# A change to a kernel

A Trainium2 kernel in Tile for eight cores. Each change is traced through the code before it is run; then its result is given, and at the end why.

## The inputs

From the reference program:

~~~python
kernel_name = 'mk_audio_tower_d1_tok_audfeat256_r4_5776eb'
~~~

The reference program's inputs, by name, type and shape, before any split over the cores:

~~~text
x: bfloat16 [8, 750, 64]
L0_tok_w_real: bfloat16 [64, 64, 16]
L0_tok_w_imag: bfloat16 [64, 64, 16]
L0_tok_phases: bfloat16 [16]
L0_attn_W_ih_0: bfloat16 [256, 64]
L0_attn_W_hh_0: bfloat16 [256, 256]
L0_attn_b_ih_0: bfloat16 [256]
L0_attn_b_hh_0: bfloat16 [256]
L0_attn_W_ih_1: bfloat16 [256, 256]
L0_attn_W_hh_1: bfloat16 [256, 256]
L0_attn_b_ih_1: bfloat16 [256]
L0_attn_b_hh_1: bfloat16 [256]
L0_attn_fc_w: bfloat16 [64, 256]
L0_attn_fc_b: bfloat16 [64]
L0_ffn_w1s: bfloat16 [255, 64]
L0_ffn_b1s: bfloat16 [255]
L0_ffn_w2s: bfloat16 [255, 64, 64]
L0_ffn_b2s: bfloat16 [255, 64]
~~~

## The kernel

This version passes the check below.

~~~python
import itertools
import concourse.bass as bass
import concourse.tile as tile
from concourse import mybir
from concourse.masks import make_identity
F32, BF, F16, I32 = mybir.dt.float32, mybir.dt.bfloat16, mybir.dt.float16, mybir.dt.int32
A = mybir.AluOpType
AF = mybir.ActivationFunctionType
AX = mybir.AxisListType
ET = mybir.EngineType
L, C, CP = 12, 62, 63
WARM = 14
TOL = 2.0 ** -9
NT = 6
PIECES = ((0, 2), (2, 4), (4, 5), (5, 6))
def input_shard_spec():
    return {"x": (("core_a", "core_b", "hbm"), None, None)}
def kernel(tc, ins, outs):
    nc = tc.nc
    out = outs[0]
    g = lambda n: ins["L0_" + n][tuple(slice(None) for _ in ins["L0_" + n].shape)]
    x = ins["x"][:, :, :]
    mm = nc.tensor.matmul
    with tc.sbuf_pool(name="const", bufs=1) as cp:
        T = lambda shape, dt, name: cp.tile(shape, dt, name=name)
        idb = T([128, 128], BF, "idb")
        idh = T([128, 128], F16, "idh")
        I2 = T([128, 64], F16, "I2")
        warm = T([128, 512], BF, "warm")
        xx = T([128, 832], BF, "xx")
        xe = T([128, 384], BF, "xe")
        xT = T([128, NT, 132], BF, "xT")
        ph = T([128, 16], BF, "ph")
        off = T([128, 1], F32, "off")
        w2 = T([128, 64, 16], BF, "w2")
        w2r = T([128, 16, 64], BF, "w2r")
        wT = T([128, 8, 128], F16, "wT")
        Wst = T([128, 3, 2, 256], BF, "Wst")
        WT = T([128, 3, 2, 256], BF, "WT")
        U0s = T([128, 2, 64], BF, "U0s")
        U0 = T([66, 256], BF, "U0")
        b1 = T([128, 256], BF, "b1")
        fcs = T([64, 256], BF, "fcs")
        fcT = T([128, 2, 64], BF, "fcT")
        fcb = T([128, 64], BF, "fcb")
        w1s = T([128, 2, 64], BF, "w1s")
        w1T = T([128, 256], BF, "w1T")
        fb1 = T([128, 2], BF, "fb1")
        pb1 = T([128, 2], F32, "pb1")
        nb1 = T([128, 1], F32, "nb1")
        fb2 = T([128, 2, 64], BF, "fb2")
        W2 = [T([128, 4 << e, 64], BF, f"W2_{e}") for e in range(5)]
        W2t = T([128, 4, 64], BF, "W2t")
        ones = T([128, 128], BF, "ones")
        onec = T([128, 1], BF, "onec")
        eps = T([128, 1], F32, "eps")
        Pm = T([128, 256], BF, "Pm")
        Jm = T([128, 127], BF, "Jm")
        Iq = T([128, 2, 256], BF, "Iq")
        Sel = T([128, 2, 35], BF, "Sel")
        cur = [T([128, 2, 64], F16, f"cur{i}") for i in range(2)]
        cur2 = [T([128, 2, 64], F16, f"curb{i}") for i in range(2)]
        h = T([128, NT, 64], F32, "h")
        h2 = T([128, NT, 64], F32, "h2")
        zT = T([66, NT, 128], F16, "zT")
        zT2 = T([66, NT, 128], F16, "zT2")
        H0 = T([128, L, 2, CP], F16, "H0")
        H1 = T([128, 2, NT, 128], F16, "H1")
        Esv = T([128, 2, 2, C], F16, "Esv")
        res = T([128, NT, 64], BF, "res")
        ev = [T([128, 8, (b - a) * 64], BF, f"ev{a}") for a, b in PIECES]
        flag = T([1, 1], I32, "flag")
        mv = T([128, NT, 2], F32, "mv")
        rs = T([128, NT], F32, "rs")
        nm = T([128, NT], F32, "nm")
        z2 = T([128, NT, 64], F32, "z2")
        zz = T([128, NT, 128], F16, "zz")
        zzT = T([128, NT, 128], F16, "zzT")
        ccT = T([128, NT, 128], BF, "ccT")
        ab = T([128, NT, 256], F32, "ab")
        gl = T([128, NT, 256], F32, "gl")
        zd = T([128, NT, 128], F16, "zd")
        PmR = T([128, 5, 128], BF, "PmR")
        GG = T([128, NT, 35], F32, "GG")
        GT = T([128, NT, 2, 128], BF, "GT")
        Ak = [T([128, 5, 128], F16, f"Ak{i}") for i in range(2)]
        Y = [T([128, 35, 64], BF, f"Y{i}") for i in range(2)]
        YU = [T([128, 8, 64], BF, f"YU{i}") for i in range(2)]
        nc.vector.memset(warm[:], 0.0)
        nc.vector.memset(off[0:64], 0.25)
        nc.vector.memset(off[64:128], 0.5)
        nc.vector.memset(xe[:], 0.0)
        nc.vector.memset(xT[:, :, 62:64], 0.0)
        nc.vector.memset(xT[:, :, 126:132], 0.0)
        nc.vector.memset(b1[:], 0.0)
        nc.vector.memset(fcb[:], 0.0)
        nc.vector.memset(fb1[:], 0.0)
        nc.vector.memset(w1s[:, 1, :], 0.0)
        nc.vector.memset(fb2[:, 1, :], 0.0)
        make_identity(nc, idb[:])
        xd = lambda o, dims: bass.AP(tensor=x.tensor, offset=o, ap=dims)
        row = lambda n: g(n).unsqueeze(0)
        load = nc.sync.dma_start
        load(out=ph[:], in_=g("tok_phases").partition_broadcast(128))
        load(out=w2[0:64], in_=g("tok_w_real"))
        load(out=w2[64:128], in_=g("tok_w_imag"))
        for b in range(2):
            load(out=xx[62 * b:62 * b + 62, :], in_=xd(64 * b, [[768, 62], [1, 832]]))
        for b in range(2):
            w = 384 - 64 * b
            load(out=xe[b:b + 1, 0:w], in_=xd((744 + b) * 64, [[w, 1], [1, w]]))
        load(out=U0s[:], in_=g("attn_W_ih_0").rearrange("(m p) k -> p m k", p=128))
        for i, n in enumerate(("W_hh_0", "W_ih_1", "W_hh_1")):
            load(out=Wst[:, i], in_=g("attn_" + n).rearrange("(m p) k -> p m k", p=128))
        load(out=U0[64:65, :], in_=row("attn_b_ih_0"))
        load(out=U0[65:66, :], in_=row("attn_b_hh_0"))
        load(out=b1[0:1, :], in_=row("attn_b_ih_1"))
        load(out=b1[1:2, :], in_=row("attn_b_hh_1"))
        load(out=fcs[:], in_=g("attn_fc_w")[:, :])
        load(out=fcb[0:1, :], in_=row("attn_fc_b"))
        load(out=w1s[:, 0], in_=g("ffn_w1s")[0:128, :])
        load(out=w1s[0:127, 1], in_=g("ffn_w1s")[128:255, :])
        load(out=fb1[:, 0:1], in_=g("ffn_b1s")[0:128].unsqueeze(1))
        load(out=fb1[0:127, 1:2], in_=g("ffn_b1s")[128:255].unsqueeze(1))
        w2s = g("ffn_w2s")
        for hh in range(2):
            pt = slice(64 * hh, 64 * hh + 64)
            for q, a, n in ((0, 0, 1), (1, 1 + hh, 1), (2, 3 + 2 * hh, 2)):
                load(out=W2t[pt, q:q + n], in_=w2s[a:a + n].rearrange("f d o -> d f o"))
        load(out=fb2[:, 0], in_=g("ffn_b2s")[0:128, :])
        load(out=fb2[0:127, 1], in_=g("ffn_b2s")[128:255, :])
        for e in range(5):
            n = 2 ** e
            base = 8 * n - 1
            for hh in range(2):
                v = w2s[base + hh * 4 * n:base + (hh + 1) * 4 * n].rearrange("f d o -> d f o")
                load(out=W2[e][hh * 64:hh * 64 + 64], in_=v)
        def constants():
            nc.gpsimd.memset(zT[64:66, :, :], 1.0)
            nc.gpsimd.memset(eps[:], 1e-5)
            nc.gpsimd.memset(ones[:], 1.0)
            nc.gpsimd.memset(H0[:, L - 1, :, 0:1], 0.0)
            nc.gpsimd.memset(H1[:].rearrange("p k i (b c) -> p (k i b) c", b=2)[:, :, 62:64], 0.0)
            nc.gpsimd.memset(onec[:], 1.0)
        def path_constants():
            nc.gpsimd.memset(Iq[:], 0.0)
            for q in range(2):
                nc.gpsimd.tensor_copy(Iq[:, q, 128 * q:128 * q + 128], idb[:])
            nc.gpsimd.memset(Pm[:, 0:1], 0.0)
            nc.gpsimd.memset(Pm[:, 255:256], -1.0)
            nc.gpsimd.tensor_tensor(Jm[:], idb[:, 0:127], idb[:, 127:128].to_broadcast([128, 127]), A.subtract)
            for lv in range(7):
                n = 2 ** lv
                ch = Pm[:, 2 * n - 1:4 * n - 1].rearrange("p (n s) -> p n s", s=2)
                par = Pm[:, n - 1:2 * n - 1]
                nc.gpsimd.tensor_tensor(ch[:, :, 0], par, idb[:, n - 1:2 * n - 1], A.subtract)
                nc.gpsimd.tensor_tensor(ch[:, :, 1], par, Jm[:, n - 1:2 * n - 1], A.add)
            for hh in range(2):
                half = slice(64 * hh, 64 * hh + 64)
                nc.gpsimd.tensor_copy(PmR[:, 0:4, half], Pm[:, 7 + 4 * hh:11 + 4 * hh].unsqueeze(2).to_broadcast([128, 4, 64]))
                nc.gpsimd.tensor_copy(PmR[:, 4:5, half], Pm[:, 1 + hh:2 + hh].unsqueeze(2).to_broadcast([128, 1, 64]))
        def newton_rstd(r, var, pool, w):
            v = pool.tile([128, w], F32, name="nv", tag=f"nw{w}", bufs=3)
            a = pool.tile([128, w], F32, name="na", tag=f"nb{w}", bufs=3)
            yield nc.vector.tensor_scalar(v[:], var, 1e-5, 0.5, A.add, A.mult)
            yield nc.vector.tensor_scalar(r.bitcast(I32), v[:].bitcast(I32), -0.5, 1593272584.0, A.mult, A.add)
            for c in (1.50087896, 1.50000057):
                yield nc.vector.tensor_tensor(a[:], r, r, A.mult)
                yield nc.vector.tensor_tensor(a[:], a[:], v[:], A.mult)
                yield nc.vector.scalar_tensor_tensor(r, a[:], c, r, A.subtract, A.mult)
        with tc.psum_pool(name="pre", bufs=2, reuse_waits="tile") as pre, tc.sbuf_pool(name="sp", bufs=1) as sp:
            ptile = lambda shape, dt, name: pre.tile(shape, dt, name=name, tag="pre", bufs=2)
            slot = lambda j: (j + 1) % NT
            p1 = tc.psum_pool(name="p1", bufs=1, reuse_waits="tile")
            pp = p1.__enter__()
            with tc.manual_schedule(engines={ET.PE, ET.Activation, ET.DVE, ET.Pool}):
                ttile = lambda shape, dt, name: pp.tile(shape, dt, name=name, tag="t", bufs=2)
                pw = [pp.tile([128, 4, 64], F32, name="pw", tag="pw", bufs=2) for _ in range(2)]
                phcs = {}
                pwm = ttile([128, 512], F32, "pwm")
                def dummy(n):
                    for _ in range(n):
                        mm(pwm[:], lhsT=warm[:, 0:128], rhs=warm[:], start=True, stop=True)
                dummy(8)
                INV, MAGIC = 0.15915494309189535, 12582912.0
                u = sp.tile([128, 16], F32, name="u")
                kf = sp.tile([128, 16], F32, name="kf")
                cs = sp.tile([128, 16], F32, name="cs")
                chl = sp.tile([128, 2, 16], F16, name="chl")
                Dg = sp.tile([128, 2, 16, 64], F16, name="Dg")
                nc.vector.tensor_copy(idh[:], idb[:])
                nc.vector.tensor_tensor(I2[:], idb[:, 0:64], idb[:, 64:128], A.add)
                nc.vector.tensor_scalar(u[:], ph[:], INV, off[:], A.mult, A.add)
                nc.vector.tensor_scalar(kf[:], u[:], MAGIC, MAGIC, A.add, A.subtract)
                nc.vector.tensor_sub(u[:], u[:], kf[:])
                nc.scalar.activation(cs[:], u[:], AF.Sin, scale=6.2831850)
                nc.scalar.preload_act_table(AF.Sqrt)
                for q in range(2):
                    nc.scalar.copy(w2r[:, 8 * q:8 * q + 8], w2[:, :, 8 * q:8 * q + 8].rearrange("p c k -> p k c"))
                def diag(eng, hl, q):
                    k = slice(8 * q, 8 * q + 8)
                    eng.tensor_tensor(Dg[:, hl, k], I2[:].unsqueeze(1).to_broadcast([128, 8, 64]),
                                      chl[:, hl, k].unsqueeze(2).to_broadcast([128, 8, 64]), A.mult)
                px = ttile([128, NT, 128], BF, "px")
                for r in range(NT):
                    nc.tensor.transpose(px[:, r, 0:124], xx[0:124, 128 * r:128 * r + 128], idb[0:124, 0:124])
                pe = ptile([128, 3, 128], BF, "pe")
                for r in range(3):
                    nc.tensor.transpose(pe[:, r], xe[:, 128 * r:128 * r + 128], idb[:])
                def xput(copy, r0, r1):
                    copy(xT[:, r0:r1, 0:128].rearrange("p r (b c) -> p r b c", b=2)[:, :, :, 0:62],
                         px[:, r0:r1, 0:124].rearrange("p r (b c) -> p r b c", b=2))
                nc.vector.tensor_copy(chl[:, 0], cs[:])
                nc.vector.tensor_sub(chl[:, 1], cs[:], chl[:, 0])
                diag(nc.gpsimd, 1, 1)
                diag(nc.vector, 0, 0)
                diag(nc.vector, 1, 0)
                diag(nc.vector, 0, 1)
                xput(nc.scalar.copy, 0, 3)
                xput(nc.vector.tensor_copy, 3, 6)
                nc.vector.tensor_copy(xT[:, 0:3, 0:128].rearrange("p r (b c) -> p r b c", b=2)[:, :, :, 62:63],
                                      pe[:, :, 0:2].unsqueeze(3))
                constants()
                def wtrans(i, copy=None):
                    pwt = ttile([128, 2, 256], BF, "pwt")
                    for k in range(2):
                        for m in range(2):
                            nc.tensor.transpose(pwt[:, k, m * 128:m * 128 + 128], Wst[:, i, m, k * 128:k * 128 + 128], idb[:])
                    if copy is None:
                        return lambda: nc.vector.tensor_copy(WT[:, i], pwt[:])
                    copy(WT[:, i], pwt[:])
                for q in range(2):
                    for t in range(2):
                        for m in range(4):
                            k = 8 * q + 2 * m + t
                            for hl in range(2):
                                mm(pw[q][64 * t:64 * t + 64, m], lhsT=w2r[:, k], rhs=Dg[:, hl, k],
                                   start=(m == 0 and hl == 0), stop=(hl == 1), skip_group_check=True)
                    ms = slice(4 * q, 4 * q + 4)
                    nc.scalar.copy(wT[:, ms, 0:64], pw[q][:])
                    nc.vector.tensor_sub(wT[:, ms, 64:128], pw[q][:], wT[:, ms, 0:64])
                pu = ptile([64, 256], BF, "pu")
                for m in range(2):
                    nc.tensor.transpose(pu[:, m * 128:m * 128 + 128], U0s[:, m], idb[:])
                nc.scalar.copy(U0[0:64, :], pu[:])
                wtrans(0, nc.scalar.copy)
                wtrans(1, nc.vector.tensor_copy)
                mv1 = sp.tile([128, NT, 2], F32, name="mv1")
                rs1 = sp.tile([128, NT], F32, name="rs1")
                st1 = sp.tile([128, NT, 6], F32, name="st1")
                xc = sp.tile([128, NT, 64], F32, name="xc")
                z1 = sp.tile([128, NT, 64], F16, name="z1")
                def conv(j, m0=0, m1=8):
                    v = slot(j)
                    if m0 == 0:
                        pool, tag = (pre, "pre") if v == 4 else (pp, "pw" if v == 1 else "phc")
                        phcs[v] = pool.tile([128, 64], F32, name="phc", tag=tag, bufs=2)
                    for m in range(m0, m1):
                        d, r = divmod(j + m, 6)
                        for hl in range(2):
                            mm(phcs[v][:], lhsT=xT[:, r, d:d + 128], rhs=wT[:, m, 64 * hl:64 * hl + 64],
                               start=(m == 0 and hl == 0), stop=(m == 7 and hl == 1))
                def bn(v):
                    yield nc.vector.bn_stats(out=st1[:, v], in_=phcs[v][:])
                    yield nc.vector.bn_aggr(out=mv1[:, v], in_=st1[:, v])
                def keep(v):
                    nc.vector.tensor_copy(h[:, v], phcs[v][:])
                def scale(v):
                    nc.vector.tensor_scalar(z1[:, v], h[:, v], mv1[:, v, 0:1], rs1[:, v:v + 1], A.subtract, A.mult)
                def root(v):
                    nc.scalar.activation(rs1[:, v:v + 1], mv1[:, v, 1:2], AF.Sqrt, bias=eps[:])
                def inverse(v):
                    nc.vector.reciprocal(rs1[:, v:v + 1], rs1[:, v:v + 1])
                def zput(a, b):
                    pz = ptile([64, 3, 128], F16, "pz")
                    for v in range(a, b):
                        nc.tensor.transpose(pz[:, v - a], z1[:, v], idh[:])
                    nc.vector.tensor_copy(zT[0:64, a:b, :], pz[:, 0:b - a])
                def newton(mvj, r, eng):
                    v = sp.tile([128, 1], F32, name="nv", tag="nv1", bufs=3)
                    a = sp.tile([128, 1], F32, name="na", tag="na1", bufs=3)
                    yield eng.tensor_scalar(v[:], mvj[:, 1:2], 1e-5, 0.5, A.add, A.mult)
                    yield eng.tensor_scalar(r.bitcast(I32), v[:].bitcast(I32), -0.5, 1593272584.0, A.mult, A.add)
                    for c in (1.50087896, 1.50000057):
                        yield eng.tensor_scalar(a[:], v[:], r, r, A.mult, A.mult)
                        yield eng.tensor_scalar(r, a[:], c, r, A.subtract, A.mult)
                def run(*gens):
                    gens = list(gens)
                    while gens:
                        gens = [x for x in gens if next(x, None) is not None]
                conv(5)
                conv(0)
                conv(1)
                run(bn(0))
                root(0)
                b1s, b2s = bn(1), bn(2)
                keep(0)
                run(b1s)
                root(1)
                nc.scalar.preload_act_table(AF.Gelu)
                inverse(0)
                keep(1)
                next(b2s)
                scale(0)
                inverse(1)
                next(b2s)
                scale(1)
                run(newton(mv1[:, 2], rs1[:, 2:3], nc.gpsimd))
                conv(2)
                copy2 = wtrans(2)
                zput(0, 1)
                conv(3, 0, 4)
                copy2()
                keep(2)
                n3 = itertools.chain(bn(3), newton_rstd(rs1[:, 3:4], mv1[:, 3, 1:2], sp, 1))
                run(itertools.islice(n3, 2))
                keep(3)
            def fc_weights():
                pf = ptile([128, 2, 64], BF, "pf")
                for k in range(2):
                    nc.tensor.transpose(pf[:, k], fcs[:, k * 128:k * 128 + 128], idb[0:64, 0:64])
                nc.vector.tensor_copy(fcT[:], pf[:])
            def w1_weights():
                p1 = ptile([64, 256], BF, "p1t")
                for m in range(2):
                    nc.tensor.transpose(p1[:, m * 128:m * 128 + 128], w1s[:, m], idb[:])
                nc.vector.tensor_copy(w1T[0:64, :], p1[:])
                nc.vector.tensor_copy(w1T[64:128, :], p1[:])
            def late_weights():
                nc.vector.memset(nb1[:], -3.0e38)
                nc.vector.tensor_copy(pb1[:], fb1[:])
                nc.vector.tensor_scalar(nb1[0:127], fb1[0:127, 0:1], -1.0, None, A.mult)
                for q in range(2):
                    for b, a, w in ((1, 1, 1), (2, 3, 2)):
                        nc.vector.tensor_tensor(Sel[:, q, b:b + w], Iq[:, q, a:a + w], Iq[:, q, a + w:a + 2 * w], A.add)
                    nc.vector.tensor_copy(Sel[:, q, 0:1], Iq[:, q, 0:1])
                    for e in range(5):
                        w = 2 ** e
                        with nc.allow_low_precision("sums of zeros and a one"):
                            nc.vector.tensor_reduce(Sel[:, q, 3 + w:3 + 2 * w], Iq[:, q, 8 * w - 1:16 * w - 1].rearrange("p (m q) -> p q m", q=w),
                                                    AX.X, A.add)
            def zv(l):
                return zT[:, slot(l // 2), 64 * (l % 2):64 * (l % 2) + C]
            def h1(l, k=slice(None)):
                if l < 0:
                    return H1[:, k, NT - 1, 63:63 + C]
                return H1[:, k, l // 2, 64 * (l % 2):64 * (l % 2) + C]
            def h0(l, k):
                return H0[:, l, k, 1:1 + C] if l >= 0 else H0[:, L - 1, k, 0:C]
            class Steps:
                def __init__(self, pool):
                    self.pool, self.p0, self.p1 = pool, {}, {}
                def u0(self, i, l, last=False):
                    ps = self.p0[i] = self.pool.tile([128, 2, C], F32, name="ps0", tag="t", bufs=2)
                    for m in range(2):
                        mm(ps[:, m], lhsT=U0[:, m * 128:m * 128 + 128], rhs=zv(l), start=(m == 0), stop=(last and m == 1), skip_group_check=True)
                def hh0(self, i, l):
                    for k in range(2):
                        for m in range(2):
                            mm(self.p0[i][:, m], lhsT=WT[:, 0, k, m * 128:m * 128 + 128], rhs=h0(l - 1, k), start=False, stop=(k == 1), skip_group_check=True)
                def tanh0(self, i, l):
                    nc.scalar.activation(H0[:, l, :, 1:1 + C], self.p0.pop(i)[:], AF.Tanh)
                def b1(self, i):
                    ps = self.p1[i] = self.pool.tile([128, 2, C], F32, name="ps1", tag="pw", bufs=2)
                    for m in range(2):
                        mm(ps[:, m], lhsT=b1[:, m * 128:m * 128 + 128], rhs=ones[:, 0:C], start=(m == 0), stop=False, skip_group_check=True)
                def ih1(self, i, l, last=False):
                    for k in range(2):
                        for m in range(2):
                            mm(self.p1[i][:, m], lhsT=WT[:, 1, k, m * 128:m * 128 + 128], rhs=h0(l, k), start=False, stop=(last and k == 1), skip_group_check=True)
                def hh1(self, i, l):
                    for k in range(2):
                        for m in range(2):
                            mm(self.p1[i][:, m], lhsT=WT[:, 2, k, m * 128:m * 128 + 128], rhs=h1(l - 1, k), start=False, stop=(k == 1), skip_group_check=True)
                def tanh1(self, i, l):
                    nc.scalar.activation(h1(l), self.p1.pop(i)[:], AF.Tanh)
            def fc(j):
                po = ptile([128, 64], F32, "po")
                for k in range(2):
                    mm(po[:], lhsT=H1[:, k, j], rhs=fcT[:, k], start=(k == 0), stop=False)
                mm(po[:], lhsT=ones[:], rhs=fcb[:], start=False, stop=True)
                yield nc.vector.tensor_add(h2[:, j], h[:, slot(j)], po[:])
                st = sp.tile([128, 6], F32, name="bnst", tag="bnst", bufs=6)
                yield nc.vector.bn_stats(out=st[:], in_=h2[:, j])
                yield nc.vector.bn_aggr(out=mv[:, j], in_=st[:])
            def normal(j):
                for dst in (zz[:, j, 0:64], z2[:, j]):
                    yield nc.vector.tensor_scalar(dst, h2[:, j], mv[:, j, 0:1], rs[:, j:j + 1], A.subtract, A.mult)
                yield low(j) or True
            def touch(pool, weights):
                pw = pool.tile([1, 4], F32, name="touch", tag="phc", bufs=2)
                for w in weights:
                    mm(pw[:], lhsT=onec[:], rhs=w[:, 0:4, 0], start=True, stop=True)
            def batch(a, b):
                v, w, r = sp.tile([128, b - a], F32, name="bv"), sp.tile([128, b - a], F32, name="bw"), rs[:, a:b]
                p = nc.gpsimd
                p.tensor_scalar(v[:], mv[:, a:b, 1], 1e-5, 0.5, A.add, A.mult)
                p.tensor_scalar(r.bitcast(I32), v[:].bitcast(I32), -0.5, 1593272584.0, A.mult, A.add)
                for c in (1.50087896, 1.50000057):
                    p.tensor_tensor(w[:], r, r, A.mult)
                    p.tensor_tensor(w[:], w[:], v[:], A.mult)
                    p.tensor_scalar(w[:], w[:], c, None, A.subtract)
                    p.tensor_tensor(r, w[:], r, A.mult)
                p.tensor_scalar(w[:], r, -1.0, None, A.mult)
                p.tensor_tensor(nm[:, a:b], mv[:, a:b, 0], w[:], A.mult)
            def shift(j, eng):
                eng.tensor_scalar(nm[:, j:j + 1], mv[:, j, 0:1], rs[:, j:j + 1], -1.0, A.mult, A.mult)
            def normal_act(j):
                for dst in (zz[:, j, 0:64], z2[:, j]):
                    nc.scalar.activation(dst, h2[:, j], AF.Identity, bias=nm[:, j:j + 1], scale=rs[:, j:j + 1])
            def low(j):
                nc.vector.tensor_sub(zz[:, j, 64:128], z2[:, j], zz[:, j, 0:64])
            def ztr(j, eng=nc.scalar.copy):
                pz = ptile([128, 128], F16, "pz2")
                nc.tensor.transpose(pz[:], zz[:, j], idh[:])
                eng(zzT[:, j], pz[:])
                for hh in range(2):
                    eng(zd[64 * hh:64 * hh + 64, j], pz[0:64])
            def score(j):
                pS = ptile([128, 2, 128], F32, "pS")
                for q in range(2):
                    mm(pS[:, q], lhsT=w1T[:, 128 * q:128 * q + 128], rhs=zzT[:, j], start=(q == 0), stop=(q == 1), skip_group_check=True)
                nc.vector.tensor_scalar(ccT[:, j], pS[:, 0], nb1[:], None, A.is_gt)
                return pS
            def magnitude(j, pS, q):
                nc.scalar.activation(ab[:, j, 128 * q:128 * q + 128], pS[:, q], AF.Abs, bias=pb1[:, q:q + 1])
            def gelu(j):
                nc.scalar.activation(gl[:, j], ab[:, j], AF.Gelu)
            def scored(j):
                pS = score(j)
                for q in range(2):
                    magnitude(j, pS, q)
                gelu(j)
            def masked(j, a, b, pool, tag="pa"):
                pa = pool.tile([128, 4, 128], F32, name="pa", tag=tag, bufs=2)
                for s in range(a, b):
                    mm(pa[:, s - a], lhsT=PmR[:, s], rhs=ccT[:, j], start=(s == a), stop=(s == b - 1), skip_group_check=True)
                nc.vector.scalar_tensor_tensor(Ak[j % 2][:, a:b], pa[:, 0:b - a], -0.5,
                                               zd[:, j].unsqueeze(1).to_broadcast([128, b - a, 128]), A.is_gt, A.mult)
            def onpath(j):
                pq = ptile([128, 2, 128], F32, "pq")
                for q in range(2):
                    mm(pq[:, q], lhsT=Pm[:, 128 * q:128 * q + 128], rhs=ccT[:, j], start=(q == 0), stop=(q == 1), skip_group_check=True)
                return pq
            def gated(j, pq):
                nc.vector.scalar_tensor_tensor(GT[:, j].rearrange("p q t -> p (q t)"), pq[:].rearrange("p q t -> p (q t)"), -0.5, gl[:, j],
                                               A.is_gt, A.mult)
            def gates(j):
                pgg = ptile([128, 35], F32, "pgg")
                for q in range(2):
                    mm(pgg[:], lhsT=GT[:, j, q], rhs=Sel[:, q], start=(q == 0), stop=(q == 1))
                nc.scalar.copy(GG[:, j], pgg[:])
            def ysum(j, py):
                for q in range(2):
                    mm(py[:, j], lhsT=GT[:, j, q], rhs=fb2[:, q], start=(j == 0 and q == 0), stop=False, skip_group_check=True)
                for src, n in ((YU[j % 2], 4 if j < NT - 1 else 8), (Y[j % 2][:, 19:35], 0 if j < NT - 1 else 16)):
                    for q in range(n):
                        mm(py[:, j], lhsT=idb[:], rhs=src[:, q], start=False, stop=False, skip_group_check=True)
                nc.vector.tensor_add(res[:, j], h2[:, j], py[:, j])
            class Experts:
                def __init__(self, j, pool, fill):
                    self.j, self.pool, self.fill, self.pt = j, pool, fill, None
                def bank(self):
                    return self.pool.tile([128, 8, 64], F32, name="pt", tag="pt", bufs=3)
                def slip(self, k):
                    for fn in self.fill.get(k, ()):
                        fn()
                def gate(self, pt, q0, w):
                    j = self.j
                    nc.vector.tensor_tensor(Y[j % 2][:, q0:q0 + w], pt[:, 0:w], GG[:, j, q0:q0 + w].unsqueeze(2).to_broadcast([128, w, 64]), A.mult)
                def upper(self):
                    Aj = Ak[self.j % 2]
                    self.top, self.mid = self.bank(), self.bank()
                    mm(self.top[:, 0:4], lhsT=Aj[:, 4], rhs=W2t[:], start=True, stop=True)
                    self.slip(0)
                    for s in range(4):
                        for e in range(3):
                            n = 1 << e
                            mm(self.mid[:, n - 1:2 * n - 1], lhsT=Aj[:, s], rhs=W2[e][:, s * n:(s + 1) * n],
                               start=(s == 0 and e == 0), stop=(s == 3), skip_group_check=True)
                        if s == 2:
                            self.slip(1)
                            if self.j:
                                self.gate(self.top, 0, 4)
                def leaves(self, a, b, pt=None):
                    Yj, Uj, Aj = Y[self.j % 2], YU[self.j % 2], Ak[self.j % 2]
                    for u in range(a, b):
                        v, s = divmod(u, 4)
                        if s == 0:
                            self.pt = self.bank() if pt is None or v < 2 else pt
                        if v == 2 and self.j == NT - 1:
                            if s == 0:
                                for e0, e1 in ((0, 6), (6, 8)):
                                    pt = self.pt if e0 == 0 else self.bank()
                                    for k in range(4):
                                        mm(pt[:, 0:e1 - e0], lhsT=Aj[:, k], rhs=W2[4][:, 16 * k + 8 + e0:16 * k + 8 + e1], start=(k == 0), stop=(k == 3),
                                           skip_group_check=True)
                                        if e0 == 0:
                                            self.slip(9 + k)
                                    self.gate(pt, 27 + e0, e1 - e0)
                            continue
                        rhs = W2[3][:, s * 8:s * 8 + 8] if v == 0 else W2[4][:, 16 * s + 8 * v - 8:16 * s + 8 * v]
                        mm(self.pt[:], lhsT=Aj[:, s], rhs=rhs, start=(s == 0), stop=(s == 3), skip_group_check=True)
                        if u == 0:
                            self.slip(2)
                            if not self.j:
                                self.gate(self.top, 0, 4)
                            self.gate(self.mid, 4, 7)
                        if u == 1:
                            self.slip(3)
                        if 3 <= u < 11:
                            self.slip(u + 1)
                        if s < 3:
                            continue
                        self.gate(self.pt, 11 + 8 * v, 8)
                        if v == 0:
                            nc.gpsimd.tensor_tensor(Uj[:], Yj[:, 0:8], Yj[:, 11:19], A.add)
                            nc.gpsimd.tensor_tensor(Uj[:, 0:3], Uj[:, 0:3], Yj[:, 8:11], A.add)
                        if v == 1 and self.j < NT - 1:
                            nc.gpsimd.tensor_tensor(Uj[:], Uj[:], Yj[:, 19:27], A.add)
                        if v == 2:
                            nc.gpsimd.tensor_tensor(Uj[:], Uj[:], Yj[:, 27:35], A.add)
                            nc.gpsimd.tensor_tensor(Uj[:, 0:4], Uj[:, 0:4], Uj[:, 4:8], A.add)
                            self.slip(12)
            with tc.manual_schedule(engines={ET.PE, ET.Activation, ET.DVE, ET.Pool}):
                n = L + WARM
                ls = [(-WARM + i) % L for i in range(n)]
                st = Steps(pp)
                st.u0(0, ls[0], last=True)
                for i in range(n + 1):
                    if i < n:
                        l = ls[i]
                        if i > 0:
                            st.hh0(i, l)
                        st.tanh0(i, l)
                        if l == L - 1 and WARM - L <= i < n - 1:
                            nc.vector.tensor_copy(Esv[:, 0], H0[:, L - 1, :, 1:1 + C])
                    if i > 0:
                        l = ls[i - 1]
                        st.ih1(i - 1, l, last=(i == 1))
                        if i == WARM + 3:
                            run(fc(0))
                            run(newton(mv[:, 0], rs[:, 0:1], nc.vector))
                            run(normal(0))
                        if i > 1:
                            st.hh1(i - 1, l)
                        st.tanh1(i - 1, l)
                        if l == L - 1 and WARM - L <= i - 1 < n - 1:
                            nc.vector.tensor_copy(Esv[:, 1], h1(L - 1))
                    if i == 0:
                        zput(1, 2)
                        conv(3, 4, 8)
                        run(itertools.islice(n3, 3), bn(4))
                        scale(2)
                        run(newton(mv1[:, 4], rs1[:, 4:5], nc.gpsimd))
                        path_constants()
                        keep(4)
                    if 0 < i < 5:
                        conv(4, 2 * i - 2, 2 * i)
                    if i == 1:
                        run(itertools.islice(n3, 3))
                    if i == 2:
                        zput(2, 3)
                        run(n3)
                        scale(3)
                    if i == 4:
                        zput(3, 4)
                        n5 = itertools.chain(bn(5), newton_rstd(rs1[:, 5:6], mv1[:, 5, 1:2], sp, 1))
                        run(itertools.islice(n5, 2))
                        keep(5)
                        run(itertools.islice(n5, 2))
                        scale(4)
                    if i == 5:
                        run(itertools.islice(n5, 3))
                    if i == 6:
                        zput(4, 5)
                        run(n5)
                        scale(5)
                    if i == 8:
                        zput(5, 6)
                    if i == 9:
                        fc_weights()
                    if i == 14:
                        w1_weights()
                    if i + 1 < n:
                        st.u0(i + 1, ls[i + 1])
                    if i < n:
                        st.b1(i)
                    if i == 10:
                        late_weights()
                    k = i - (WARM + 3)
                    if k == 2:
                        run(fc(1))
                        n1 = newton_rstd(rs[:, 1:2], mv[:, 1, 1:2], sp, 1)
                    if k == 4:
                        run(fc(2))
                    if k == 5:
                        ztr(0, nc.vector.tensor_copy)
                        run(itertools.islice(n1, 3))
                    if k == 6:
                        pS = score(0)
                        run(itertools.islice(n1, 3))
                        run(fc(3))
                    if k == 7:
                        magnitude(0, pS, 0)
                        masked(0, 4, 5, pp, "phc")
                        run(n1)
                        masked(0, 0, 4, pp, "phc")
                        shift(1, nc.vector)
                    if k == 8:
                        magnitude(0, pS, 1)
                        gelu(0)
                    if i in (15, 16):
                        touch(pp, [W2t] if i == 15 else W2[0:2])
                pq = onpath(0)
                gated(0, pq)
                normal_act(1)
                low(1)
                run(fc(4))
                D = sp.tile([128, 2, 2, C], F32, name="D")
                dm = sp.tile([128, 1], F32, name="dm")
                di = sp.tile([128, 1], BF, name="di")
                ends = (H0[:, L - 1, :, 1:1 + C], h1(L - 1))
                nc.gpsimd.tensor_sub(D[:, 0], ends[0], Esv[:, 0])
                nc.gpsimd.tensor_sub(D[:, 1], ends[1], Esv[:, 1])
                def spread():
                    nc.vector.tensor_reduce(dm[:], D[:].rearrange("p a b c -> p (a b c)"), AX.X, A.max, apply_absolute_value=True)
                    nc.vector.tensor_scalar(di[:], dm[:], TOL, None, A.is_gt)
                def verdict():
                    pd = ptile([1, 1], F32, "pd")
                    mm(pd[:], lhsT=di[:], rhs=onec[:], start=True, stop=True)
                    nc.vector.tensor_copy(flag[:], pd[:])
                p1.__exit__(None, None, None)
                with tc.psum_pool(name="p4", bufs=1, reuse_waits="tile") as pp:
                    py = pp.tile([128, NT, 64], F32, name="py")
                    def filling(j):
                        f = {k: [] for k in range(13)}
                        add = lambda k, fn, *args: f[k].append(lambda: fn(*args))
                        if j + 1 < NT:
                            add(1, scored, j + 1)
                            add(3, masked, j + 1, 4, 5, pp)
                            add(3, masked, j + 1, 0, 4, pp)
                            f[4].append(lambda: gated(j + 1, onpath(j + 1)))
                            add(8, gates, j + 1)
                        if j + 2 < NT:
                            add(7, normal_act, j + 2)
                            add(8, low, j + 2)
                            add(11, ztr, j + 2)
                        if j > 0:
                            add(10, ysum, j - 1, py)
                        return f
                    def first(again=False):
                        f = {k: [] for k in range(13)}
                        add = lambda k, fn, *args: f[k].append(lambda: fn(*args))
                        add(1, gates, 0)
                        add(2, ztr, 1)
                        add(4, scored, 1)
                        if not again:
                            add(3, spread)
                        add(6, masked, 1, 4, 5, pp)
                        add(6, masked, 1, 0, 4, pp)
                        f[7].append(lambda: gated(1, onpath(1)))
                        add(7, normal_act, 2)
                        if not again:
                            add(5, verdict)
                        add(8, low, 2)
                        f[0].append(lambda: run(fc(5)))
                        add(0, batch, 2, 6)
                        add(12, gates, 1)
                        add(12, ztr, 2)
                        t = Experts(0, pp, f)
                        t.upper()
                        return t
                    t0 = first()
                    t0.leaves(0, 10)
                    bad = nc.values_load(flag[:], min_val=0, max_val=128)
                    with tc.If(bad > 0):
                        nc.vector.tensor_copy(cur[0][:, :, 1:63], H0[:, L - 1, :, 0:C])
                        nc.vector.tensor_copy(cur[1][:, :, 1:63], h1(-1))
                        nc.vector.tensor_copy(zT2[:, 0:5], zT[:, 1:6])
                        nc.vector.tensor_copy(zT2[:, 5:6], zT[:, 0:1])
                        with tc.For_i(0, C, 1):
                            with tc.For_i(0, L, 1) as l:
                                ps = [ptile([128, 2, C], F32, f"ps{i}") for i in range(2)]
                                zl = zT2[:].rearrange("p i t -> p (i t)")[:, bass.ds(l * 64, C)]
                                for i in range(2):
                                    for m in range(2):
                                        mw = slice(m * 128, m * 128 + 128)
                                        if i == 0:
                                            mm(ps[0][:, m], lhsT=U0[:, mw], rhs=zl, start=(m == 0), stop=False, skip_group_check=True)
                                        else:
                                            mm(ps[1][:, m], lhsT=b1[:, mw], rhs=ones[:, 0:C], start=(m == 0), stop=False, skip_group_check=True)
                                        for w, r in (((0, 0),), ((1, 0), (2, 1)))[i]:
                                            for k in range(2):
                                                mm(ps[i][:, m], lhsT=WT[:, w, k, mw], rhs=cur[r][:, k, 1:63], start=False,
                                                   stop=(k == 1 and w != 1), skip_group_check=True)
                                    nc.scalar.activation(cur[i][:, :, 1:63], ps[i][:], AF.Tanh)
                                nc.vector.tensor_copy(H1[:].rearrange("p k i t -> p k (i t)")[:, :, bass.ds(l * 64, C)], cur[1][:, :, 1:63])
                            for i in range(2):
                                nc.vector.tensor_copy(cur2[i][:, :, 1:62], cur[i][:, :, 1:62])
                                nc.vector.tensor_copy(cur[i][:, :, 2:63], cur2[i][:, :, 1:62])
                                nc.vector.memset(cur[i][:, :, 1:2], 0.0)
                        for j in range(2):
                            run(fc(j))
                            run(newton(mv[:, j], rs[:, j:j + 1], nc.vector))
                            run(normal(j))
                        ztr(0)
                        for j in range(2, 5):
                            run(fc(j))
                        scored(0)
                        masked(0, 4, 5, pp)
                        masked(0, 0, 4, pp)
                        gated(0, onpath(0))
                        first(True).leaves(0, 10, t0.pt)
                    t0.leaves(10, 12)
                    for j in range(1, NT):
                        t = Experts(j, pp, filling(j))
                        t.upper()
                        t.leaves(0, 12)
                    ysum(NT - 1, py)
            with tc.collective(replica_groups=[list(range(8))], shared_outs=[e[:] for e in ev], sems=len(PIECES)) as c:
                for i, (a, b) in enumerate(PIECES):
                    inc = c.remote_dma_broadcast_einops(ev[i][:], res[:, a:b].rearrange("p j o -> p (j o)"), remote_sem=c.sems[i],
                                                        repeat="R p f -> S p R f")
                    c.wait_inc(c.sems[i], inc, acquire=[ev[i][:]])
            for i, (a, b) in enumerate(PIECES):
                for j in range(a, b):
                    for bb in range(2):
                        w = C if 2 * j + bb < 3 else C - 1
                        dst = bass.AP(tensor=out[:, :, :].tensor, offset=(2 * j + bb) * 64, ap=[[768, w], [735 * 64, 8], [1, 64]])
                        eng = nc.scalar if i == len(PIECES) - 1 and bb else nc.sync
                        eng.dma_start(out=dst, in_=ev[i][64 * bb:64 * bb + w, :, 64 * (j - a):64 * (j - a) + 64])
~~~

## The check

Each version is built for the chip and then run in the instruction-level simulator with its race detector on. The run must end, and the outputs must be finite and agree with the reference within bounds. A version can fail by a data race, a semaphore race, a deadlock, NaN or inf, wrong values, a read of memory that it has not written, or a refusal by the build. The simulator fills memory that was never written with NaN and refuses most reads of bytes that still belong to an earlier tile. Tile gives a tile its slot at its first write; tiles of one tag take their slots in the order in which the code first writes them, while other ready work may be reordered; a deadlock over slots is found when the kernel is built.

## Change 1, to the kernel above

~~~diff
--- before.py
+++ after.py
@@ -403,8 +403,6 @@
                     p.tensor_tensor(r, w[:], r, A.mult)
                 p.tensor_scalar(w[:], r, -1.0, None, A.mult)
                 p.tensor_tensor(nm[:, a:b], mv[:, a:b, 0], w[:], A.mult)
-            def shift(j, eng):
-                eng.tensor_scalar(nm[:, j:j + 1], mv[:, j, 0:1], rs[:, j:j + 1], -1.0, A.mult, A.mult)
             def normal_act(j):
                 for dst in (zz[:, j, 0:64], z2[:, j]):
                     nc.scalar.activation(dst, h2[:, j], AF.Identity, bias=nm[:, j:j + 1], scale=rs[:, j:j + 1])
@@ -480,8 +478,7 @@
                                start=(s == 0 and e == 0), stop=(s == 3), skip_group_check=True)
                         if s == 2:
                             self.slip(1)
-                            if self.j:
-                                self.gate(self.top, 0, 4)
+                            self.gate(self.top, 0, 4)
                 def leaves(self, a, b, pt=None):
                     Yj, Uj, Aj = Y[self.j % 2], YU[self.j % 2], Ak[self.j % 2]
                     for u in range(a, b):
@@ -503,8 +500,6 @@
                         mm(self.pt[:], lhsT=Aj[:, s], rhs=rhs, start=(s == 0), stop=(s == 3), skip_group_check=True)
                         if u == 0:
                             self.slip(2)
-                            if not self.j:
-                                self.gate(self.top, 0, 4)
                             self.gate(self.mid, 4, 7)
                         if u == 1:
                             self.slip(3)
@@ -539,9 +534,8 @@
                         l = ls[i - 1]
                         st.ih1(i - 1, l, last=(i == 1))
                         if i == WARM + 3:
-                            run(fc(0))
-                            run(newton(mv[:, 0], rs[:, 0:1], nc.vector))
-                            run(normal(0))
+                            c0, c1 = (itertools.chain(fc(j), newton(mv[:, j], rs[:, j:j + 1], nc.vector), normal(j)) for j in range(2))
+                            run(itertools.islice(c0, 5))
                         if i > 1:
                             st.hh1(i - 1, l)
                         st.tanh1(i - 1, l)
@@ -590,23 +584,17 @@
                         late_weights()
                     k = i - (WARM + 3)
                     if k == 2:
-                        run(fc(1))
-                        n1 = newton_rstd(rs[:, 1:2], mv[:, 1, 1:2], sp, 1)
-                    if k == 4:
-                        run(fc(2))
+                        run(c0, itertools.islice(c1, 7))
                     if k == 5:
                         ztr(0, nc.vector.tensor_copy)
-                        run(itertools.islice(n1, 3))
+                        run(itertools.islice(c1, 2))
                     if k == 6:
+                        run(c1, fc(2))
                         pS = score(0)
-                        run(itertools.islice(n1, 3))
-                        run(fc(3))
                     if k == 7:
                         magnitude(0, pS, 0)
                         masked(0, 4, 5, pp, "phc")
-                        run(n1)
                         masked(0, 0, 4, pp, "phc")
-                        shift(1, nc.vector)
                     if k == 8:
                         magnitude(0, pS, 1)
                         gelu(0)
@@ -614,9 +602,7 @@
                         touch(pp, [W2t] if i == 15 else W2[0:2])
                 pq = onpath(0)
                 gated(0, pq)
-                normal_act(1)
-                low(1)
-                run(fc(4))
+                run(fc(3), fc(4))
                 D = sp.tile([128, 2, 2, C], F32, name="D")
                 dm = sp.tile([128, 1], F32, name="dm")
                 di = sp.tile([128, 1], BF, name="di")
@@ -653,19 +639,19 @@
                         f = {k: [] for k in range(13)}
                         add = lambda k, fn, *args: f[k].append(lambda: fn(*args))
                         add(1, gates, 0)
-                        add(2, ztr, 1)
-                        add(4, scored, 1)
+                        add(0, ztr, 1)
+                        add(2, scored, 1)
                         if not again:
                             add(3, spread)
-                        add(6, masked, 1, 4, 5, pp)
-                        add(6, masked, 1, 0, 4, pp)
-                        f[7].append(lambda: gated(1, onpath(1)))
+                        add(4, masked, 1, 4, 5, pp)
+                        add(4, masked, 1, 0, 4, pp)
+                        f[6].append(lambda: gated(1, onpath(1)))
                         add(7, normal_act, 2)
                         if not again:
                             add(5, verdict)
                         add(8, low, 2)
-                        f[0].append(lambda: run(fc(5)))
-                        add(0, batch, 2, 6)
+                        f[1].append(lambda: run(fc(5)))
+                        add(1, batch, 2, 6)
                         add(12, gates, 1)
                         add(12, ztr, 2)
                         t = Experts(0, pp, f)
~~~

### Trace

1. Hunks in order.
 - `shift` is deleted; it wrote `nm[:, j]`.
 - `upper` gates `self.top` after `slip(1)` for every j, and `leaves` loses its j = 0 version. Touches: tag "pt", `Y[0][:, 0:4]`, `GG[:, 0]`.
 - At i = 17, `c0, c1` become chains of `fc`, `newton`, `normal` for tokens 0 and 1; 5 items of c0 run. Touches: tags "pre", "bnst", "nv1", "na1", and `mv`, `rs`, `zz`, `z2`.
 - k = 2, 5, 6, 7: c0 finishes, c1 is spread out, `fc(2)` moves from k = 4 to k = 6, `fc(3)` leaves the loop, and `n1` (tags "nw1", "nb1") is gone.
 - After the loop, `normal_act(1)` and `low(1)` go and `run(fc(3), fc(4))` comes.
 - `first`: `ztr(1)` goes to slip 0, `scored(1)` to 2, `masked(1)` to 4, `gated(1)` to 6, `fc(5)` and `batch(2, 6)` to 1.

2. `shift` removed. Is `nm[:, 1]` still read? The readers are `normal_act(j)` calls: `add(7, normal_act, 2)` in `first` and `add(7, normal_act, j + 2)` with j from 1 in `filling`. They read columns 2 to 5, all written by `nm[:, a:b]` in `batch(2, 6)`. No caller of `shift` remains. Column 1 is simply unread.

3. Generator counts. `fc` yields 3 times, `newton` 2 + 2·2 = 6, `normal` 3, so each chain has 12 items. c0: 5 at i = 17 (3 of fc, 2 of newton); at k = 2 `run(c0, ...)` takes the remaining 7. c1: 7 at k = 2 (fc, 4 of newton), 2 at k = 5 (newton complete), and `run(c1, fc(2))` takes the last 3. `islice` stops without pulling an extra item, so nothing is dropped. `run` ends a generator on None; `yield low(j) or True` guards the one that would return it. The generator expression is unpacked at once, and `fc(j)` and the others bind j as arguments, so the late bodies do not see a changed j.

4. Does each `fc` read finished H1? `ls[i] = (i - 14) % 12`, and `tanh1(i - 1)` runs at trip i. Token 1 needs l = 2, 3, from indices 16 and 17, run at trips 17 and 18; `fc(1)` runs at i = 19. Token 2 needs l = 4, 5, run at trips 19 and 20; `fc(2)` runs at i = 23. Tokens 3 and 4 need l = 6 to 9, finished by trip 24; they run after the loop, whose last trip 26 writes l = 11. `fc(5)` follows later still. All reads follow the final writes.

5. Token 0 path. `ztr(0, ...)` at k = 5 reads `zz[:, 0]`, both halves of which c0 wrote at k = 2. `score(0)` at k = 6 reads `zzT[:, 0]`; `masked(0)` at k = 7 reads `zd[:, 0]`, written by the same `ztr`. Nothing here is read before its write.

6. Small tags. Could the new `newton` for token 1 exceed `bufs=3` of "nv1" and "na1"? First writes come in the order tokens-in-slot 2 and 4 (`nc.gpsimd`), then c0, then c1. The fourth takes the first one's slot, whose last use is in `run(newton(mv1[:, 2], ...))`, long before. c0 and c1 overlap at k = 2 with no more than two live tiles of three. "bnst" has 6 buffers and the number of `fc` calls is unchanged. Operands are the ones `newton` takes for token 0: [128, 1] fp32 pointers, both of one dtype as the Trainium skill's scalar operand section wants. Formula: two steps of (v·r² − c)·r flip the sign twice, so `rs[:, 1]` is positive.

7. Tag "pre", two slots, in the loop's end. k = 5 pz2; k = 6 po (fc 2), then pS; pS lives until `magnitude(0, pS, 1)` at k = 8. Between k = 6 and k = 8 `masked` takes "phc", not "pre". Then pq takes the other slot, whose po was read by the DVE add. `run(fc(3), fc(4))` needs both slots: the first is pS's, released by ACT at k = 8; the second is pq's, released by `gated(0, pq)`, earlier on DVE. Each wait points backward, so no cycle.

8. `upper` for j = 0. `slip(0)` issues `ztr(1)`: `zz[:, 1]` was written by c1's `normal(1)` at k = 6. After s = 2, `slip(1)` runs `gates(0)`, then `fc(5)`, then `batch`. The order of f[1] follows the appends: `add(1, gates, 0)` is first; `fc(5)` is appended before `add(1, batch, 2, 6)`. So `mv[:, 2:6]` is complete when `batch` reads it.

9. Question: does the advanced `gate(self.top, 0, 4)` read `GG[:, 0]` too soon? `nc.scalar.copy(GG[:, j], pgg[:])` is issued in `slip(1)`, just above the gate, and its inputs `GT[:, 0]` and `Sel` come from `gated(0, pq)` and trip 10. Tile then orders DVE behind ACT. The top matmul is also earlier. The gate writes Y columns 0 to 3, whose first consumer is the Pool add after v = 0. It closes.

10. Slots of "pre" in this stretch: pz2, pgg, po(5), pS, pd, pq. po(5) takes pz2's slot after ACT's three copies; pS takes pgg's after ACT's copy; pd takes po(5)'s after the DVE add. DVE waits in `gate(top)` on ACT, ACT on PE's pgg product, and PE on slots freed by earlier DVE and ACT work. No edge points to a later instruction.

11. The moved fills. `leaves` calls slip 2 at u = 0, slip 3 at u = 1 and slip u + 1 for u = 3 to 10. `scored(1)` at slip 2 reads `zzT[:, 1]` from slip 0 and writes `ccT[:, 1]`, `gl[:, 1]`. `masked(1)` at slip 4 reads that `ccT` and `zd[:, 1]`. `gated(1, onpath(1))` at slip 6 reads `gl[:, 1]`. `normal_act(2)` at slip 7 reads `rs` and `nm` from `batch`. `gates(1)` and `ztr(2)` at slip 12 follow slips 6 and 8. `verdict` at slip 5 still follows `spread` at slip 3.

12. "pt", three slots, main path: top, mid, v0, then v1 needs top's release, v2 needs mid's. Gates of both precede on DVE. In the `If`, `t0.pt` stays live across the block, so only two slots remain for top, mid, v0. v0's first product must wait for `gate(top)`. That gate now precedes u = 0 and depends only on `gates(0)`, whose PE work precedes v0 in the PE queue. v1 waits for `gate(mid)`, which does not read v0 or v1. v2 writes `t0.pt` as `leaves(0, 10, t0.pt)` gives it. No cycle.

13. The `If` data. It reruns `fc`, `newton`, `normal` for 0 and 1, then `fc(2)` to `fc(4)`, then `first(True)`: `ztr(1)` reads the rewritten `zz[:, 1]`, and `fc(5)` precedes `batch`. Everything is rebuilt from the new H1, with only `spread` and `verdict` skipped.

14. Names: `n1` has no reader left; `c0` and `c1` are used only in trips 17 to 23, after assignment. PSUM pools and bank count (pre 2, py 1, pt 3, pa 2: eight) are untouched, and SBUF does not grow.

15. Weighing. No fault was found. The riskiest new access is the earlier read of `GG[:, 0]` by `gate(self.top, 0, 4)`, closed by `add(1, gates, 0)` standing first in f[1]. Second is the split of c1, closed by the count 7 + 2 + 3 = 12. The remaining doubt is a slot order of the builder that the printed lines do not show. The forecast is a pass.

Verdict before the run: it passes the check (chance of passing: 93 in 100).

### Result

The version passed the check.

## Why change 1 passed

A near version deadlocked:

~~~text
concourse.bass_interp.DeadlockException: Deadlock detected!
Tile pt_1504 (needed by I-1505, InstMatmult from kernel.py::501) is waiting for a slot of tag 'pt' (without tag= or offset=, a tile's tag is its name) of pool 'p4' (bufs=3); all of that tag's slots are held by pt_1298, pt_1458, pt_1459.
If the tiles on a line above must be live at the same time, raise bufs= for their tag or give some of them another tag.
Core 0, ins I-1507, InstMatmult from kernel.py::420 deadlocked waiting for instruction I-1505, InstMatmult from kernel.py::501 to start in instruction I-1507
[cut]
~~~

From that version to this one:

~~~diff
--- before.py
+++ after.py
@@ -479,6 +479,5 @@
                         if s == 2:
                             self.slip(1)
-                            if self.j:
-                                self.gate(self.top, 0, 4)
+                            self.gate(self.top, 0, 4)
                 def leaves(self, a, b, pt=None):
                     Yj, Uj, Aj = Y[self.j % 2], YU[self.j % 2], Ak[self.j % 2]
@@ -502,6 +501,4 @@
                         if u == 0:
                             self.slip(2)
-                            if not self.j:
-                                self.gate(self.top, 0, 4)
                             self.gate(self.mid, 4, 7)
                         if u == 1:
~~~

The tight place is the second call, `first(True).leaves(0, 10, t0.pt)`. `t0.pt` is still held there because `t0.leaves(10, 12)` uses it after the join, so `bufs=3` leaves two "pt" slots. `upper` fills both with `self.top` and `self.mid`; the product at u = 0 needs a slot for v = 0.

In the near version, `self.gate(self.top, 0, 4)`, the last reader of top, stood inside `if u == 0:` after `self.slip(2)`, and `self.slip(2)` ran `scored(1)`. The message has the u = 0 matmul's tile pt_1504 waiting, with pt_1298, pt_1458 and pt_1459 holding the tag. These are `t0.pt`, top and mid, the three tiles live there; the last two have consecutive numbers, as `self.top, self.mid = self.bank(), self.bank()` asks for them in one line. The instruction that cannot get past it, I-1507, comes from line 420, which is the `mm` in `score` when counted back from the hunk header that puts `if s == 2:` at line 479. The gate sits in DVE order behind the compare in `score` that reads that matmul, so the slot's release waits on PE work queued behind the product that needs the slot.

Here `self.gate(self.top, 0, 4)` follows `self.slip(1)` for every j. For j = 0 it reads only the top product and the `GG[:, 0]` of `gates(0)`, and the PE work behind these and behind the DVE operations ahead of it is issued before u = 0, so top's slot comes free. The rule is in the message: a tile waits while all its tag's slots are held; the order comes from the code.

The trace in hindsight. The forecast was right. Step 12 decided it: it counted `t0.pt` as a held third slot and closed v = 0 with the earlier gate, which is what the near version lacks. Step 12 says the gate "depends only on `gates(0)`"; it also needs the top product, and on DVE it follows the `fc(5)` operations of the same slip, all fed by PE work issued before u = 0, so the conclusion stands. The counts 12, 5 + 7 and 7 + 2 + 3 recount correctly, as does the eight-bank total. The doubt left in step 15 over the builder's slot order is settled by the pass for this build and simulator; no chip run is shown.

To carry over. When fill work is moved ahead of a tile's last reader, count the tag's slots in every call, including a rerun in which an outer tile stays live, and check that the release does not wait on PE work queued behind the product needing the slot.
